# Rework of the kernel tail: hidden variance, output normalisation and stores of the last two token blocks across all engines

A Trainium2 kernel in raw Bass, reviewed for correctness before it was run.

## The reference

~~~python
import numpy as np
import jax
import jax.numpy as jnp
def _softmax(x, axis=-1):
    return jax.nn.softmax(x, axis=axis)
def _gelu(x):
    return jax.nn.gelu(x, approximate=True)
def _silu(x):
    return jax.nn.silu(x)
def _sigmoid(x):
    return jax.nn.sigmoid(x)
def _layernorm(x, axis=-1, eps=1e-05):
    m = jnp.mean(x, axis=axis, keepdims=True)
    v = jnp.var(x, axis=axis, keepdims=True)
    return (x - m) / jnp.sqrt(v + eps)
def _scatter_add(tgt, idx, src, axis=0):
    return tgt.at[idx].add(src)
def _segment_sum(src, seg, n):
    return jax.ops.segment_sum(src, seg, n)
kernel_name = 'mk_seq_postln_d1_jaxref_r4_7253f3'
def setup_inputs(seed: int=0):
    np.random.seed(seed)
    _w = jnp.asarray
    def _L0_attn_setup():
        import jax, jax.numpy as jnp
        import numpy as np
        B, N, C, H = (4, 2048, 256, 16)
        D = C // H
        EPS = 1e-05
        key = jax.random.key(seed)
        ks = jax.random.split(key, 10)
        s = 1.0 / np.sqrt(C)
        return {'x': jax.random.normal(ks[0], (B, N, C), jnp.float32), 'Wq': jax.random.uniform(ks[1], (C, C), jnp.float32, -s, s), 'bq': jax.random.uniform(ks[2], (C,), jnp.float32, -s, s), 'Wk': jax.random.uniform(ks[3], (C, C), jnp.float32, -s, s), 'bk': jax.random.uniform(ks[4], (C,), jnp.float32, -s, s), 'Wv': jax.random.uniform(ks[5], (C, C), jnp.float32, -s, s), 'bv': jax.random.uniform(ks[6], (C,), jnp.float32, -s, s), 'Wo': jax.random.uniform(ks[7], (C, C), jnp.float32, -s, s), 'bo': jax.random.uniform(ks[8], (C,), jnp.float32, -s, s), 'ln_g': jnp.ones((C,), jnp.float32), 'ln_b': jnp.zeros((C,), jnp.float32)}
    _L0_attn_in = _L0_attn_setup()
    def _L0_ffn_setup():
        import jax, jax.numpy as jnp
        import numpy as np
        LN_EPS = 1e-05
        def layer_norm(x, g, b):
            mu = jnp.mean(x, axis=-1, keepdims=True)
            var = jnp.mean(jnp.square(x - mu), axis=-1, keepdims=True)
            return (x - mu) * jax.lax.rsqrt(var + LN_EPS) * g + b
        def ternary_quant(w):
            scale = 1.0 / jnp.clip(jnp.mean(jnp.abs(w)), 1e-05)
            wq = jnp.clip(jnp.round(w * scale), -1.0, 1.0) / scale
            return w + jax.lax.stop_gradient(wq - w)
        key = jax.random.key(seed)
        ks = jax.random.split(key, 3)
        dim, hidden = (256, 1024)
        B, S = (8, 256)
        x = jax.random.normal(ks[0], (B, S, dim), dtype=jnp.float32)
        w1 = jax.random.normal(ks[1], (hidden, dim), dtype=jnp.float32) * 0.02
        w2 = jax.random.normal(ks[2], (dim, hidden), dtype=jnp.float32) * 0.02
        return {'x': x, 'ln1_g': jnp.ones((dim,), jnp.float32), 'ln1_b': jnp.zeros((dim,), jnp.float32), 'w1': w1, 'b1': jnp.zeros((hidden,), jnp.float32), 'ln2_g': jnp.ones((hidden,), jnp.float32), 'ln2_b': jnp.zeros((hidden,), jnp.float32), 'w2': w2, 'b2': jnp.zeros((dim,), jnp.float32)}
    _L0_ffn_in = _L0_ffn_setup()
    _d = {'L0_attn_x': _L0_attn_in['x'], 'L0_attn_Wq': _L0_attn_in['Wq'], 'L0_attn_bq': _L0_attn_in['bq'], 'L0_attn_Wk': _L0_attn_in['Wk'], 'L0_attn_bk': _L0_attn_in['bk'], 'L0_attn_Wv': _L0_attn_in['Wv'], 'L0_attn_bv': _L0_attn_in['bv'], 'L0_attn_Wo': _L0_attn_in['Wo'], 'L0_attn_bo': _L0_attn_in['bo'], 'L0_attn_ln_g': _L0_attn_in['ln_g'], 'L0_attn_ln_b': _L0_attn_in['ln_b'], 'L0_ffn_ln1_g': _L0_ffn_in['ln1_g'], 'L0_ffn_ln1_b': _L0_ffn_in['ln1_b'], 'L0_ffn_w1': _L0_ffn_in['w1'], 'L0_ffn_b1': _L0_ffn_in['b1'], 'L0_ffn_ln2_g': _L0_ffn_in['ln2_g'], 'L0_ffn_ln2_b': _L0_ffn_in['ln2_b'], 'L0_ffn_w2': _L0_ffn_in['w2'], 'L0_ffn_b2': _L0_ffn_in['b2']}
    _x0 = _d['L0_attn_x']
    _d['L0_attn_x'] = jax.random.normal(jax.random.fold_in(jax.random.key(seed), 1), (8, 1024, 256), dtype=_x0.dtype)
    del _x0
    return _d
def reference(L0_attn_x, L0_attn_Wq, L0_attn_bq, L0_attn_Wk, L0_attn_bk, L0_attn_Wv, L0_attn_bv, L0_attn_Wo, L0_attn_bo, L0_attn_ln_g, L0_attn_ln_b, L0_ffn_ln1_g, L0_ffn_ln1_b, L0_ffn_w1, L0_ffn_b1, L0_ffn_ln2_g, L0_ffn_ln2_b, L0_ffn_w2, L0_ffn_b2):
    def _L0_attn_ref(x, Wq, bq, Wk, bk, Wv, bv, Wo, bo, ln_g, ln_b):
        import jax, jax.numpy as jnp
        import numpy as np
        B, N, C, H = (4, 2048, 256, 16)
        D = C // H
        EPS = 1e-05
        b, n, c = x.shape
        q = x @ Wq.T + bq
        k = x @ Wk.T + bk
        v = x @ Wv.T + bv
        split = lambda z: z.reshape(b, n, H, D).transpose(0, 2, 1, 3)
        q, k, v = (split(q), split(k), split(v))
        q = jax.nn.softmax(q, axis=-1)
        k = jax.nn.softmax(k, axis=-2)
        state = jnp.einsum('bhnd,bhne->bhde', k, v)
        out = jnp.einsum('bhnd,bhde->bhne', q, state)
        out = out.transpose(0, 2, 1, 3).reshape(b, n, c)
        mu = out.mean(-1, keepdims=True)
        var = out.var(-1, keepdims=True)
        out = (out - mu) * jax.lax.rsqrt(var + EPS) * ln_g + ln_b
        return out @ Wo.T + bo
    def _L0_ffn_ref(x, ln1_g, ln1_b, w1, b1, ln2_g, ln2_b, w2, b2):
        import jax, jax.numpy as jnp
        import numpy as np
        LN_EPS = 1e-05
        def layer_norm(x, g, b):
            mu = jnp.mean(x, axis=-1, keepdims=True)
            var = jnp.mean(jnp.square(x - mu), axis=-1, keepdims=True)
            return (x - mu) * jax.lax.rsqrt(var + LN_EPS) * g + b
        def ternary_quant(w):
            scale = 1.0 / jnp.clip(jnp.mean(jnp.abs(w)), 1e-05)
            wq = jnp.clip(jnp.round(w * scale), -1.0, 1.0) / scale
            return w + jax.lax.stop_gradient(wq - w)
        h = layer_norm(x, ln1_g, ln1_b)
        h = jnp.einsum('bsd,hd->bsh', h, ternary_quant(w1)) + b1
        h = jax.nn.gelu(h, approximate=False)
        h = layer_norm(h, ln2_g, ln2_b)
        out = jnp.einsum('bsh,dh->bsd', h, ternary_quant(w2)) + b2
        return out
    x = L0_attn_x
    x = _layernorm(x + _L0_attn_ref(x, L0_attn_Wq, L0_attn_bq, L0_attn_Wk, L0_attn_bk, L0_attn_Wv, L0_attn_bv, L0_attn_Wo, L0_attn_bo, L0_attn_ln_g, L0_attn_ln_b), axis=-1)
    x = _layernorm(x + _L0_ffn_ref(x, L0_ffn_ln1_g, L0_ffn_ln1_b, L0_ffn_w1, L0_ffn_b1, L0_ffn_ln2_g, L0_ffn_ln2_b, L0_ffn_w2, L0_ffn_b2), axis=-1)
    return x
_drawn_inputs = setup_inputs
def setup_inputs(seed=0):
    import zlib
    import numpy as np
    out = dict(_drawn_inputs(seed))
    spreads = {'L0_attn_ln_g': (1.0, 0.2),
     'L0_attn_ln_b': (0.0, 0.1),
     'L0_ffn_ln1_g': (1.0, 0.2),
     'L0_ffn_ln1_b': (0.0, 0.1),
     'L0_ffn_b1': (0.0, 0.1),
     'L0_ffn_ln2_g': (1.0, 0.2),
     'L0_ffn_ln2_b': (0.0, 0.1),
     'L0_ffn_b2': (0.0, 0.1)}
    factors = {'L0_attn_bq': 8.0, 'L0_attn_bk': 8.0}
    for name, (base, spread) in spreads.items():
        noise = np.random.default_rng([zlib.crc32(name.encode()), seed]).standard_normal(out[name].shape)
        drawn = base * np.exp(spread * noise) if base else spread * noise
        out[name] = jnp.asarray(drawn.astype(out[name].dtype))
    for name, factor in factors.items():
        out[name] = (out[name] * factor).astype(out[name].dtype)
    return out
~~~

## The kernel before

This version passed the check below.

Parts that the change does not touch are left out, as marked.

~~~python
from contextlib import ExitStack
import numpy as np
import concourse.bass as bass
from concourse import mybir
F32 = mybir.dt.float32
F32R = mybir.dt.float32r
ALU = mybir.AluOpType
ACT = mybir.ActivationFunctionType
AX_X = mybir.AxisListType.X
P = 128
EPS = 1e-5
ROUNDER = 1.5 * 2.0 ** 23
VEC = {}
_at = 0
for _name, _n in (("bk", 2), ("ln_g", 2), ("ln_b", 2), ("ln1_g", 2), ("ln1_b", 2),
                  ("b1", 8), ("ln2_g", 8), ("ln2_b", 8)):
    VEC[_name] = (_at, _n)
    _at += _n
NVEC = _at
SEEDED = (0, 1)
ATTEND_AT = (2, 3, 2, 0, 3, 2, 0, 3)
ROW = {"bq": 0, "bv": 1, "bo": 2, "b2": 3}
# ... lines 23 to 25 left out
def both_halves(nc, x_tok, x_first, x_chan, wq, wk, wv, wo, w1, w2, vecs_d, rows_d, ident_d, mask_d, x1_scratch, out):
    NB, _, T, C = x_tok.shape
    N = T * P
    CH = C // P
    D = 16
    HEADS = C // D
    PAIRS = T // 2
    GROUP = 4
    NG = T // GROUP
    HALF = N // 2
    QUART = N // 4
    SPARKS = 11
    F = w1.shape[2]
    FC = F // P
    RW = C + P
    TB = 4
    TOK = TB * P
    NK = NB * T // TB
    RING = 4
    FIRST_AT = (9, 10, 12, 15, 16, 17, 18, 19)
    HT_AT = (0, 2)
    SUM_AT = 25
    USES = FC + CH + 1
    DEPTH = 4
    POOL_SQ = 6
    PIECES = 2
    XB = 4
    assert NB % 2 == 0 and CH == 2 and T == 8 and T == 2 * TB and FC == 8
    with ExitStack() as ctx:
        def sb(name, shape, dt=F32):
            return ctx.enter_context(nc.sbuf_tensor(name, shape, dt))
        def sem(name):
            return ctx.enter_context(nc.semaphore(name))
        ring = ctx.enter_context(nc.psum_tensor("ring", [P, 4, 512], F32))
        ff_yps = ctx.enter_context(nc.psum_tensor("qps_sps_aps_then_y", [P, TB, 512], F32))
# ... lines 61 to 106 left out
        znm = sb("znm", [P, T])
        zss = sb("zss", [P, T])
        veZ = sb("veZ", [P, T])
        vaZ = sb("vaZ", [P, T])
        inv_c = sb("inv_c", [P, T])
        eps = sb("eps", [P, T])
        rsZ = sb("rsZ", [P, T])
        nmr = sb("nmr", [P, T])
        nhalf = sb("nhalf", [P, T])
        fence = sb("fence", [P, 1])
        last_var = sb("last_var", [P, T])
        l_root = sb("l_root", [P, 2, TB])
        tern_bias = sb("tern_bias", [P, 3])
        spark = sb("spark", [P, 1])
        ff_xn = sb("ff_xn", [P, TB, C])
        ff_g_hi = sb("ff_g_hi", [P, FC], F32R)
        ff_flat, ff_g_safe, ff_g_all, ff_g_inv, ff_rho, ff_sig = (sb(n, [P, FC]) for n in
                                                ("ff_flat", "ff_g_safe", "ff_g_all", "ff_g_inv", "ff_rho", "ff_sig"))
        ff_gain1 = sb("ff_gain1", [P, CH])
        ff_rs1 = sb("ff_rs1", [P, TB])
        ff_bnZ, ff_mvZ, ff_veZ, ff_rsZ = sb("ff_bnZ", [P, TB, 6]), sb("ff_mvZ", [P, TB, 2]), sb("ff_veZ", [P, TB]), sb("ff_rsZ", [P, TB])
        ff_nmr = sb("ff_nmr", [P, TB])
        ff_sums = sb("ff_sums", [P, TB])
        ff_nmu = sb("ff_nmu", [P, TB])
        ff_msq = sb("ff_msq", [P, TB])
# ... lines 132 to 136 left out
        def dying(name, shape, dt=F32):
            return early.enter_context(nc.sbuf_tensor(name, shape, dt))
# ... lines 139 to 190 left out
        pt_tr, pt_hi_ok, pt_lo_ok = (sem(s) for s in ("pt_tr", "pt_hi_ok", "pt_lo_ok"))
        et_tr, et_hi_ok, et_lo_ok = (sem(s) for s in ("et_tr", "et_hi_ok", "et_lo_ok"))
        q_seed = sem("q_seed")
        xe_mm, xe_ok = (sem(s) for s in ("xe_mm", "xe_ok"))
        e_inv, s_mm, s_norm, s_mask, s_sum, s_mean = (
            sem(s) for s in ("e_inv", "s_mm", "s_norm", "s_mask", "s_sum", "s_mean"))
        st_tr, st_ok = (sem(s) for s in ("st_tr", "st_ok"))
        m_mm, m_cent, r_hi_ok, r_lo_ok = (sem(s) for s in ("m_mm", "m_cent", "r_hi_ok", "r_lo_ok"))
        ap_mm, a_stat, a_var, a_eps, a_rstd = (sem(s) for s in ("ap_mm", "a_stat", "a_var", "a_eps", "a_rstd"))
        y_out = sem("y_out")
        z_ok, z_mean, z_sq, z_var, z_eps, z_rstd, z_fin, x1_ok = (
            sem(s) for s in ("z_ok", "z_mean", "z_sq", "z_var", "z_eps", "z_rstd", "z_fin", "x1_ok"))
        l_diag_ok, l_centred, l_hidden_root, l_hidden_inv, l_root_ok = (
            sem(n) for n in ("l_diag_ok", "l_centred", "l_hidden_root", "l_hidden_inv", "l_root_ok"))
        x1_out = sem("x1_out")
        f_one, f_two = sem("f_one"), sem("f_two")
        ff_x1_in = [sem(f"ff_x1_in{n}") for n in range(XB)]
        ff_g_step, ff_w2_ok, ff_s_ok, ff_gain_ok = sem("ff_g_step"), sem("ff_w2_ok"), sem("ff_s_ok"), sem("ff_gain_ok")
        ff_n_rstd, ff_n_ok = sem("ff_n_rstd"), sem("ff_n_ok")
        ff_x1c_ok = sem("ff_x1c_ok")
        ff_ht_tr, ff_ht_hi_ok, ff_ht_lo_ok = (sem(s) for s in ("ff_ht_tr", "ff_ht_hi_ok", "ff_ht_lo_ok"))
        ff_h_mm, ff_gelu_ok, ff_hi_ok, ff_lo_ok, ff_sq_ok = (sem(s) for s in ("ff_h_mm", "ff_gelu_ok", "ff_hi_ok", "ff_lo_ok", "ff_sq_ok"))
        ff_y_mm = sem("ff_y_mm")
        ff_sum_p, ff_sum_d = sem("ff_sum_p"), sem("ff_sum_d")
        ff_r_tr, ff_r_sum, ff_r_mean, ff_r_sq, ff_r_var, ff_r_eps, ff_r_rstd = (
# ... lines 216 to 220 left out
        P_ADDS = POOL_SQ - 1
        D_ADDS = FC - POOL_SQ
# ... lines 223 to 251 left out
        def ff_ht_bank(k, c):
            return ring[:, (USES * k + HT_AT[c]) % RING]
        def ff_sum_bank(k):
            return ring[:, (USES * k + SUM_AT) % RING]
        l_diag = zjunk[:, 0:TB, 0:P]
        block = ctx.enter_context(nc.Block())
        @block.sync
        def _(sp):
# ... lines 260 to 288 left out
                    else:
                        sp.dma_start(x1_scratch[b, :, gs, 0:C], z_last[:, gs]).then_inc(x1_out, 16)
            def ff_load(k):
                n = C if k // 2 == NB - 1 else C + 1
                sp.dma_start(ff_x1[:, k % XB, :, 0:n], x1_scratch[k // 2, :, (k % 2) * TB:(k % 2 + 1) * TB, 0:n]
                             ).then_inc(ff_x1_in[k % XB], 16)
            def ff_load_over(k):
                sp.wait_ge(ff_n_ok, TB * (k - XB + 1))
                sp.wait_ge(ff_x1c_ok, PIECES * (k - XB + 1))
                ff_load(k)
            def ff_store(k):
                dst = out[k // 2, :, (k % 2) * TB:(k % 2 + 1) * TB]
                sp.wait_ge(ff_o_ok, TB * (k + 1))
                sp.dma_start(dst, ff_z[:, k % 2]).then_inc(ff_o_out[k % 2], 16)
            chan_load(2)
            sp.dma_start(wv_full[:], wv).then_inc(w_in[2], 16)
            sp.dma_start(ident[:], ident_d).then_inc(m_in, 16)
            sp.dma_start(mask[:], mask_d).then_inc(m_in, 16)
            sp.dma_start(rows[:, 1:], rows_d[:, 1:]).then_inc(rows_in, 16)
            for b in range(NB):
                if b >= 1:
                    chan_load(b + 2)
                store(b - 2)
                if b == 4:
                    sp.wait_ge(f_tern, 4)
# ... lines 314 to 322 left out
                ff_load(k)
            store(NB - 2)
            ff_load_over(XB)
            store(NB - 1)
            sp.wait_ge(x1_out, 16 * NG * NB)
            for k in range(1, NK):
                if k >= 2:
                    ff_store(k - 2)
                if k + XB < NK:
                    ff_load_over(k + XB)
            ff_store(NK - 2)
            for g in range(2):
                sp.wait_ge(l_act, g + 2)
                if g == 1:
                    sp.wait_ge(l_dve, 1)
                sp.dma_start(out[NB - 1, :, T - TB + 2 * g:T - TB + 2 * g + 2], ff_z[:, (NK - 1) % 2, 2 * g:2 * g + 2]
                             ).then_inc(ff_o_out[(NK - 1) % 2], 16)
            sp.wait_ge(ff_o_out[0], 8 * NK)
            sp.wait_ge(ff_o_out[1], 8 * NK + 16)
        @block.gpsimd
        def _(pool):
            nc.gpsimd.memset(nhalf[:], -0.5).then_inc(half_ok, 1)
            for n, value in enumerate((ROUNDER + 1.0, 2.0, -1.0)):
                nc.gpsimd.memset(tern_bias[:, n:n + 1], value).then_inc(half_ok, 1)
            def chan_lo(b, c):
                if not 1 <= b < NB:
                    return
# ... lines 350 to 364 left out
            def tok_c(b, g):
# ... lines 366 to 371 left out
                nc.gpsimd.tensor_tensor(xt[:, b % 2, ts], xt[:, b % 2, ts],
                                        c_row[:].rearrange("p (o c) -> p o c", o=1).to_broadcast([P, GROUP, C]),
                                        ALU.add).then_inc(xt_c_ok, 1)
                pool.wait_ge(xt_c_ok, NG * b + g + 1)
            def q_normalise(b, g):
# ... lines 377 to 384 left out
            def attention_rstd(b, g):
# ... lines 386 to 388 left out
                pool.wait_ge(a_var, T * b + GROUP * (g + 1))
                nc.gpsimd.tensor_tensor(veA[:, gs], mvA[:, gs, 1], eps[:, gs], ALU.add).then_inc(a_eps, 1)
                pool.wait_ge(a_eps, NG * b + g + 1)
                nc.gpsimd.tensor_tensor(rsA[:, gs], veA[:, gs], nhalf[:, gs], ALU.pow).then_inc(a_rstd, 1)
            def norm_rstd(b, g):
                if not 0 <= b < NB:
# ... lines 395 to 397 left out
                pool.wait_ge(z_sq, T * b + GROUP * (g + 1))
                nc.gpsimd.tensor_tensor(vaZ[:, gs], zss[:, gs], inv_c[:, gs], ALU.mult).then_inc(z_var, 1)
                pool.wait_ge(z_var, n)
                nc.gpsimd.tensor_tensor(veZ[:, gs], vaZ[:, gs], eps[:, gs], ALU.add).then_inc(z_eps, 1)
                pool.wait_ge(z_eps, n)
                nc.gpsimd.tensor_tensor(rsZ[:, gs], veZ[:, gs], nhalf[:, gs], ALU.pow).then_inc(z_rstd, 1)
                pool.wait_ge(z_rstd, n)
                nc.gpsimd.tensor_tensor(nmr[:, gs], znm[:, gs], rsZ[:, gs], ALU.mult).then_inc(z_fin, 1)
                nc.gpsimd.tensor_tensor(vaZ[:, gs], vaZ[:, gs], rsZ[:, gs], ALU.mult).then_inc(z_fin, 1)
                pool.wait_ge(z_fin, 4 * n - 2)
                nc.gpsimd.tensor_tensor(vaZ[:, gs], vaZ[:, gs], rsZ[:, gs], ALU.mult).then_inc(z_fin, 1)
                pool.wait_ge(z_fin, 4 * n - 1)
                var = last_var[:, gs] if b == NB - 1 else z[:, gs, C]
                nc.gpsimd.tensor_tensor(var, vaZ[:, gs], eps[:, gs], ALU.add).then_inc(z_fin, 1)
            def ternary_round(n, first):
                pool.wait_ge(f_scale, n + 1)
# ... lines 414 to 417 left out
            def ff_norm_rstd(k):
# ... lines 419 to 423 left out
                if k // 2 == NB - 1:
                    pool.wait_ge(z_fin, 4 * NG * NB)
                    var = last_var[:, (k % 2) * TB:(k % 2 + 1) * TB]
                nc.gpsimd.tensor_tensor(ff_rs1[:], var, nhalf[:, 0:TB], ALU.pow).then_inc(ff_n_rstd, 1)
            def ff_hidden_rstd(k):
                if not 0 <= k < NK:
                    return
                pool.wait_ge(ff_r_eps, k + 1)
                wait_for(pool, ff_z_ok, TB * k)
                nc.gpsimd.tensor_tensor(ff_rsH[:], ff_var[:], nhalf[:, 0:TB], ALU.pow).then_inc(ff_r_rstd, 1)
            def ff_mean_square(k):
                if not 0 <= k < NK:
                    return
                pool.wait_ge(ff_r_mean, k + 1)
                wait_for(pool, ff_r_var, k)
                nc.gpsimd.tensor_tensor(ff_msq[:], ff_nmu[:], ff_nmu[:], ALU.mult).then_inc(ff_r_sq, 1)
            def ff_out_rstd(k):
                if not 0 <= k < NK:
                    return
                pool.wait_ge(ff_z_var, TB * (k + 1))
                nc.gpsimd.tensor_tensor(ff_veZ[:], ff_mvZ[:, :, 1], eps[:, 0:TB], ALU.add).then_inc(ff_z_eps, 1)
                pool.wait_ge(ff_z_eps, k + 1)
                wait_for(pool, ff_o_ok, TB * k)
                nc.gpsimd.tensor_tensor(ff_rsZ[:], ff_veZ[:], nhalf[:, 0:TB], ALU.pow).then_inc(ff_z_rstd, 1)
            def ff_keep_residual(k, piece):
# ... lines 449 to 457 left out
                nc.gpsimd.tensor_tensor(ff_x1c[:, k % 2, ts], ff_x1[:, k % XB, ts, 0:C],
                                        ff_c_row[:].rearrange("p (o c) -> p o c", o=1).to_broadcast([P, n, C]),
                                        ALU.add).then_inc(ff_x1c_ok, 1)
            def ff_square_sum(k, m):
                if not 0 <= k < NK:
                    return
                pool.wait_ge(ff_sq_ok, FC * k + m + 1)
                if m > 1:
                    pool.wait_ge(ff_sum_p, P_ADDS * k + m - 1)
                else:
                    wait_for(pool, ff_sum_d, D_ADDS * k)
                a = ff_sq[:, 0] if m == 1 else ff_accp[:]
                nc.gpsimd.tensor_tensor(ff_accp[:], a, ff_sq[:, m], ALU.add).then_inc(ff_sum_p, 1)
            nc.gpsimd.memset(inv_c[:], 1.0 / C).then_inc(half_ok, 1)
            nc.gpsimd.memset(eps[:], EPS).then_inc(half_ok, 1)
            pool.wait_ge(half_ok, 6)
            pool.wait_ge(first_hi_ok, 4)
            nc.gpsimd.tensor_tensor(xc_lo[0][:, :, first_cols(3)], first_raw(3), xc_hi[0][:, :, first_cols(3)].bitcast(F32),
                                    ALU.subtract).then_inc(second_lo_ok, 1)
            pool.wait_ge(second_lo_ok, 1)
            pool.wait_ge(w_high[1], 1)
# ... lines 479 to 554 left out
                ff_out_rstd(k - 4)
                ff_square_sum(k - 2, 5)
                ff_norm_rstd(k + 1)
                ff_keep_residual(k - 1, 0)
                ff_keep_residual(k - 1, 1)
                ff_square_sum(k - 1, 1)
                ff_mean_square(k - 2)
                ff_square_sum(k - 1, 2)
                ff_hidden_rstd(k - 2)
                ff_square_sum(k - 1, 3)
            ff_square_sum(NK - 1, 4)
            ff_out_rstd(NK - 3)
            for m in range(5, FC):
                ff_square_sum(NK - 1, m)
            ff_out_rstd(NK - 2)
            ff_mean_square(NK - 1)
        @block.scalar
        def _(act):
            def chan_hi(b):
                if not 1 <= b < NB:
                    return
                if b == 1:
                    act.wait_ge(second_in, 16)
                else:
                    act.wait_ge(xc_in, 16 * (b - 1))
                    act.wait_ge(k_mm, CH * (b - 1))
                nc.scalar.copy(xc_hi[b % 2][:], ek[:] if b == 1 else xc[:]).then_inc(xc_hi_ok, 1)
            def weight_high(n):
# ... lines 583 to 959 left out
            ff_square_and_high(NK - 1, 3)
            ff_square_and_high(NK - 1, 4)
            ff_gelu(NK - 1, 5)
            ff_gelu(NK - 1, 6)
            ff_square_and_high(NK - 1, 5)
            ff_square_and_high(NK - 1, 6)
            ff_gelu(NK - 1, 7)
            ff_square_and_high(NK - 1, 7)
            nc.scalar.activation(spark[:], eps[:, 0:1], ACT.Sqrt)
            ff_normalise_out(NK - 3, (0, 1, 2, 3))
            act.wait_ge(ff_r_mean, NK)
            for t in range(TB):
                nc.scalar.activation(l_diag[:, t], ident[:], ACT.Copy, scale=ff_nmu[:, t:t + 1]).then_inc(l_diag_ok, 1)
            act.wait_ge(ff_r_eps, NK)
            nc.scalar.activation(l_root[:, 0], ff_var[:], ACT.Sqrt).then_inc(l_hidden_root, 1)
            ff_normalise_out(NK - 2, (0, 1, 2, 3))
            def last_root(g):
                act.wait_ge(ff_z_var, TB * (NK - 1) + 2 * g + 2)
                nc.scalar.activation(l_root[:, 1, 2 * g:2 * g + 2], l_mv[:, 2 * g:2 * g + 2, 1], ACT.Sqrt, bias=eps[:, 0:1]
                                     ).then_inc(l_root_ok, 1)
            def last_normalise(n):
                act.wait_ge(l_nmr, n // 2 + 1)
                nc.scalar.activation(ff_z[:, (NK - 1) % 2, n], ff_z[:, (NK - 1) % 2, n], ACT.Identity,
                                     bias=l_shift[:, n:n + 1], scale=l_rs[:, n:n + 1]).then_inc(l_act, 1)
            last_root(0)
            last_normalise(0)
            last_normalise(1)
            last_root(1)
            last_normalise(2)
        @block.vector
        def _(dve):
            nc.vector.memset(ones[:], 1.0).then_inc(consts, 1)
            nc.vector.memset(part[:].bitcast(F32), 2.0 / P).then_inc(consts, 1)
            def split_lo(out, full, hi):
                return nc.vector.tensor_tensor(out, full, hi.bitcast(F32), ALU.subtract)
            def weight_low(n):
                dve.wait_ge(w_high[n], 1)
                w = w_raw[:, n].rearrange("p a c -> p (a c)")
                hi, lo = (v[:, n].rearrange("p a c -> p (a c)") for v in (w_hi, w_lo))
                split_lo(lo, w, hi).then_inc(w_ready[n], 1)
# ... lines 1000 to 1010 left out
            def q_centre(b, v):
# ... lines 1012 to 1014 left out
                nc.vector.tensor_tensor(
                    qw[b % 2][:, 2 * v:2 * v + 2].rearrange("p t (h d) -> p (t h) d", d=D),
                    q_bank(v).rearrange("p (h d) -> p h d", d=D),
                    qmx[:, v % 2].rearrange("p (h o) -> p h o", o=1).to_broadcast([P, 2 * HEADS, D]),
                    ALU.subtract).then_inc(q_sub, 1)
            def q_denominator(b, g):
                if not 0 <= b < NB:
                    return
                dve.wait_ge(q_exp, NG * b + g + 1)
                nc.vector.tensor_reduce(qsum[:, g], qw[b % 2][:, g * GROUP:(g + 1) * GROUP].rearrange(
                    "p t (h d) -> p (t h) d", d=D), AX_X, ALU.add).then_inc(q_sum, 1)
            def q_inverse(b, g):
                if not 0 <= b < NB:
# ... lines 1028 to 1043 left out
            def folded_bias():
# ... lines 1045 to 1048 left out
                nc.vector.scalar_tensor_tensor(
                    out=bias1[:], in0=bsum[:], scalar=wstep[:, 0:1],
                    in1=vecs[:, VEC["b1"][0]:VEC["b1"][0] + FC], op0=ALU.mult, op1=ALU.add).then_inc(f_out, 1)
            def folded_rows():
                dve.wait_ge(f_rows, 1)
                nc.vector.tensor_scalar(ff_u_row[:], qps[:, 0:C], wstep[:, 1:2], None, ALU.mult).then_inc(f_out, 1)
                nc.vector.scalar_tensor_tensor(
                    out=ff_c_row[:], in0=qps[:, C:2 * C], scalar=wstep[:, 1:2], in1=rows[:, ROW["b2"]],
                    op0=ALU.mult, op1=ALU.add).then_inc(f_out, 1)
            def k_maximum(b, c):
                if not 0 <= b < NB:
                    return
                dve.wait_ge(k_mm, CH * b + c + 1)
                nc.vector.tensor_reduce(kmx[:, c:c + 1], ring[:, 2 * c:2 * c + 2].rearrange(
                    "p a n -> p (a n)"), AX_X, ALU.max).then_inc(k_max, 1)
                dve.wait_ge(k_max, CH * b + c + 1)
                nc.vector.tensor_scalar(kbm[:, c:c + 1], kmx[:, c:c + 1], vec("bk", c), None, ALU.add
# ... lines 1066 to 1069 left out
            def state(b):
# ... lines 1071 to 1074 left out
                for c in range(CH):
                    nc.vector.scalar_tensor_tensor(
                        out=s_f[:, c], in0=sps[:, c * C + c * P:c * C + (c + 1) * P], scalar=einv[:, c:c + 1],
                        in1=rows[:, ROW["bv"], c * P:(c + 1) * P], op0=ALU.mult, op1=ALU.add).then_inc(s_norm, 1)
                dve.wait_ge(s_norm, CH * (b + 1))
                for c in range(CH):
# ... lines 1081 to 1083 left out
                for c in range(CH):
                    s0, s1 = s_cols(c)
                    nc.vector.tensor_reduce(srow[:, c:c + 1], r_f[:, c, s0:s1], AX_X, ALU.add).then_inc(s_sum, 1)
                dve.wait_ge(s_sum, CH * (b + 1))
                nc.vector.tensor_scalar(nmean[:], srow[:], -1.0 / C, None, ALU.mult).then_inc(s_mean, 1)
            def projected(b):
                if not 0 <= b < NB:
# ... lines 1091 to 1149 left out
            def ff_split_gain():
# ... lines 1151 to 1165 left out
                dve.wait_ge(ff_g_step, 8)
                nc.vector.tensor_scalar(ff_sig[:], ff_flat[:], -1.0 / F, None, ALU.mult).then_inc(ff_g_step, 1)
            def ff_sum_columns():
                dve.wait_ge(ff_g_step, 9)
                nc.vector.tensor_copy(ff_w2[:, :, C], ff_sig[:]).then_inc(ff_s_ok, 1)
                dve.wait_ge(ff_s_ok, 1)
                nc.vector.tensor_tensor(ff_w2[:, :, C + 1], ff_sig[:], ff_w2[:, :, C].bitcast(F32), ALU.subtract
                                        ).then_inc(ff_s_ok, 1)
            def ff_norm_apply(k, ts):
                if not 0 <= k < NK:
                    return
# ... lines 1177 to 1181 left out
            def ff_ht_low(k, c):
# ... lines 1183 to 1185 left out
                nc.vector.scalar_tensor_tensor(
                    out=ff_ht_lo[:, k % 2, c], in0=ff_ht_bank(k, c), scalar=ff_gain1[:, c:c + 1],
                    in1=ff_ht_hi[:, k % 2, c].bitcast(F32), op0=ALU.mult, op1=ALU.subtract).then_inc(ff_ht_lo_ok, 1)
            def ff_act_low(k, m):
                if not 0 <= k < NK:
                    return
                dve.wait_ge(ff_hi_ok, FC * k + m + 1)
                nc.vector.scalar_tensor_tensor(
                    out=ff_a_lo[:, m % DEPTH], in0=ff_bank(k, m), scalar=ff_rho[:, m:m + 1],
                    in1=ff_a_hi[:, m % DEPTH].bitcast(F32), op0=ALU.mult, op1=ALU.subtract).then_inc(ff_lo_ok, 1)
            def ff_square_sum(k, m):
                if not 0 <= k < NK:
                    return
                dve.wait_ge(ff_sq_ok, FC * k + m + 1)
                wait_for(dve, ff_r_tr, k)
                if k == 0:
                    dve.wait_ge(xe_mm, NB)
                nc.vector.tensor_tensor(ff_accd[:], ff_sq[:, m - 1], ff_sq[:, m], ALU.add).then_inc(ff_sum_d, 1)
            def ff_square_total(k):
                if not 0 <= k < NK:
                    return
                dve.wait_ge(ff_sum_d, D_ADDS * (k + 1) - 1)
                dve.wait_ge(ff_sum_p, P_ADDS * (k + 1))
                nc.vector.tensor_tensor(ff_accd[:], ff_accd[:], ff_accp[:], ALU.add).then_inc(ff_sum_d, 1)
            def ff_hidden_mean(k):
                if not 0 <= k < NK:
                    return
                dve.wait_ge(ff_y_mm, FC * (k + 1))
                nc.vector.tensor_reduce(ff_nmu[:], ff_yps[:, :, C:C + 2], AX_X, ALU.add).then_inc(ff_r_mean, 1)
                dve.wait_ge(ff_r_mean, k + 1)
            def ff_centre_y(k, ts):
                if not 0 <= k < NK:
                    return
                for t in ts:
                    nc.vector.scalar_tensor_tensor(
                        out=ff_yc[:, t], in0=ff_u_row[:], scalar=ff_nmu[:, t:t + 1], in1=ff_yps[:, t, 0:C],
                        op0=ALU.mult, op1=ALU.add).then_inc(ff_yc_ok, 1)
            def ff_hidden_stats(k):
                if not 0 <= k < NK:
                    return
                dve.wait_ge(ff_r_tr, k + 1)
                nc.vector.tensor_reduce(ff_sums[:], ff_sum_bank(k).rearrange("p (t n) -> p t n", n=P), AX_X, ALU.add
                                        ).then_inc(ff_r_sum, 1)
                dve.wait_ge(ff_r_sum, k + 1)
                dve.wait_ge(ff_r_sq, k + 1)
                nc.vector.scalar_tensor_tensor(out=ff_var[:], in0=ff_sums[:], scalar=1.0 / F, in1=ff_msq[:],
                                               op0=ALU.mult, op1=ALU.subtract).then_inc(ff_r_var, 1)
                dve.wait_ge(ff_r_var, k + 1)
                nc.vector.tensor_scalar(ff_var[:], ff_var[:], 0.0, EPS, ALU.max, ALU.add).then_inc(ff_r_eps, 1)
            def ff_residual_free(k):
                if not 0 <= k < NK:
                    return
                dve.wait_ge(ff_r_rstd, k + 1)
                dve.wait_ge(ff_yc_ok, TB * (k + 1))
                wait_for(dve, ff_o_out[k % 2], 16 * (k // 2))
            def ff_residual(k, ts):
                if not 0 <= k < NK:
                    return
                for t in ts:
                    dve.wait_ge(ff_x1c_ok, PIECES * k + t * PIECES // TB + 1)
                    nc.vector.scalar_tensor_tensor(
                        out=ff_z[:, k % 2, t], in0=ff_yc[:, t], scalar=ff_rsH[:, t:t + 1], in1=ff_x1c[:, k % 2, t],
                        op0=ALU.mult, op1=ALU.add).then_inc(ff_z_ok, 1)
            def ff_out_stats(k, ts):
                if not 0 <= k < NK:
                    return
                for t in ts:
                    dve.wait_ge(ff_z_ok, TB * k + t + 1)
                    nc.vector.bn_stats(ff_bnZ[:, t], ff_z[:, k % 2, t]).then_inc(ff_z_stat, 1)
            def ff_out_variance(k):
                if not 0 <= k < NK:
                    return
                dve.wait_ge(ff_z_stat, TB * (k + 1))
                nc.vector.memset(fence[:], 0.0)
                for t in range(TB):
                    nc.vector.bn_aggr(ff_mvZ[:, t], ff_bnZ[:, t]).then_inc(ff_z_var, 1)
            def last_hidden_inverse():
                dve.wait_ge(l_hidden_root, 1)
                wait_for(dve, ff_z_ok, TB * (NK - 1))
                nc.vector.reciprocal(ff_rsH[:], l_root[:, 0]).then_inc(l_hidden_inv, 1)
            def last_residual(ts):
                dve.wait_ge(l_hidden_inv, 1)
                wait_for(dve, ff_o_out[(NK - 1) % 2], 16 * ((NK - 1) // 2))
                for t in ts:
                    dve.wait_ge(l_centred, t + 1)
                    dve.wait_ge(ff_x1c_ok, PIECES * (NK - 1) + t * PIECES // TB + 1)
                    nc.vector.scalar_tensor_tensor(
                        out=ff_z[:, (NK - 1) % 2, t], in0=ff_yps[:, t, 0:C], scalar=ff_rsH[:, t:t + 1],
                        in1=ff_x1c[:, (NK - 1) % 2, t], op0=ALU.mult, op1=ALU.add).then_inc(ff_z_ok, 1)
            def last_variance(g):
                dve.wait_ge(ff_z_stat, TB * (NK - 1) + 2 * g + 2)
                nc.vector.memset(fence[:], 0.0)
                for n in range(2 * g, 2 * g + 2):
                    nc.vector.bn_aggr(l_mv[:, n], ff_bnZ[:, n]).then_inc(ff_z_var, 1)
            def last_shift(g):
                ts = slice(2 * g, 2 * g + 2)
                dve.wait_ge(l_root_ok, g + 1)
                nc.vector.reciprocal(l_rs[:, ts], l_root[:, 1, ts]).then_inc(l_rstd, 1)
                dve.wait_ge(l_rstd, g + 1)
                nc.vector.scalar_tensor_tensor(out=l_shift[:, ts], in0=l_mv[:, ts, 0], scalar=-1.0, in1=l_rs[:, ts],
                                               op0=ALU.mult, op1=ALU.mult).then_inc(l_nmr, 1)
            def ff_out_shift(k):
                if not 0 <= k < NK:
                    return
                dve.wait_ge(ff_z_rstd, k + 1)
                wait_for(dve, ff_o_ok, TB * k)
                nc.vector.scalar_tensor_tensor(out=ff_nmr[:], in0=ff_mvZ[:, :, 0], scalar=-1.0, in1=ff_rsZ[:],
                                               op0=ALU.mult, op1=ALU.mult).then_inc(ff_z_nmr, 1)
            def folded_rows_out():
                dve.wait_ge(rows_mm, 1)
                nc.vector.tensor_copy(u_row[:], sps[:, 0:C]).then_inc(rows_ok, 1)
                nc.vector.tensor_tensor(c_row[:], aps[:, 0, 0:C], rows[:, ROW["bo"]], ALU.add).then_inc(rows_ok, 1)
            dve.wait_ge(w_in[0], 16)
            nc.vector.tensor_copy(w_hi[:, 0].rearrange("p a c -> p (a c)"), w_raw[:, 0].rearrange("p a c -> p (a c)")
# ... lines 1300 to 1488 left out
                ff_hidden_stats(k)
            ff_out_stats(NK - 3, (2, 3))
            ff_act_low(NK - 1, 3)
            ff_act_low(NK - 1, 4)
            ff_out_variance(NK - 3)
            ff_residual_free(NK - 2)
            ff_residual(NK - 2, (0, 1))
            ff_act_low(NK - 1, 5)
            ff_residual(NK - 2, (2, 3))
            ff_act_low(NK - 1, 6)
            ff_out_shift(NK - 3)
            ff_act_low(NK - 1, 7)
            ff_out_stats(NK - 2, (0, 1))
            ff_out_stats(NK - 2, (2, 3))
            ff_out_variance(NK - 2)
            ff_hidden_mean(NK - 1)
            ff_hidden_stats(NK - 1)
            ff_out_shift(NK - 2)
            last_hidden_inverse()
            last_residual((0, 1))
            ff_out_stats(NK - 1, (0, 1))
            last_variance(0)
            last_residual((2, 3))
            last_shift(0)
            ff_out_stats(NK - 1, (2, 3))
            last_variance(1)
            last_shift(1)
            dve.wait_ge(l_nmr, 2)
            nc.vector.tensor_scalar(ff_z[:, (NK - 1) % 2, 3], ff_z[:, (NK - 1) % 2, 3], l_rs[:, 3:4], l_shift[:, 3:4],
                                    ALU.mult, ALU.add).then_inc(l_dve, 1)
        @block.tensor
        def _(pe):
            pe.wait_ge(consts, 2)
            for n in range(SPARKS):
                nc.tensor.matmul(ring[:, 0], part[:], part[:].rearrange("p (o n) -> p o n", o=1).to_broadcast([P, 4, P]),
                                 start=True, stop=True)
            pe.wait_ge(w_ready[0], 1)
            def folded_wo_rows():
                pe.wait_ge(w_scaled, 2 * CH)
                for dst, src in ((sps[:, 0:C], wo_full), (aps[:, 0, 0:C], lnb_wo[:])):
                    for c in range(CH):
                        last = nc.tensor.matmul(dst, ones[:], src[:, c], start=(c == 0), stop=(c == CH - 1))
# ... lines 1531 to 1703 left out
            def e_transposes(b, n):
# ... lines 1705 to 1713 left out
                last.then_inc(et_tr, 1)
            def ff_bank_free(k, m):
                pe.wait_ge(ff_hi_ok, FC * k + m + 1)
                pe.wait_ge(ff_lo_ok, FC * k + m + 1)
# ... lines 1718 to 1726 left out
                    pe.wait_ge(et_lo_ok, PAIRS * (NB - 1) + 4)
                if c == 0:
                    if k >= 2:
                        ff_bank_free(k - 2, 6)
                else:
                    if k >= 1:
                        ff_bank_free(k - 1, 0)
                for t in range(TB):
                    last = nc.tensor.transpose(ff_ht_bank(k, c)[:, t * P:(t + 1) * P], ff_xn[:, t, c * P:(c + 1) * P],
                                               ident[:])
                last.then_inc(ff_ht_tr, 1)
            def ff_sum_transposes(k):
                if not 0 <= k < NK:
                    return
                if k < NK - 1:
                    pe.wait_ge(ff_sum_d, D_ADDS * (k + 1))
                    ff_bank_free(k + 1, 1)
                else:
                    pe.wait_ge(ff_sum_p, P_ADDS * k + FC - 1)
                    ff_bank_free(k, 5)
                acc = ff_accd if k < NK - 1 else ff_accp
                for t in range(TB):
                    last = nc.tensor.transpose(ff_sum_bank(k)[:, t * P:(t + 1) * P], acc[:, t * P:(t + 1) * P],
                                               ident[:])
                last.then_inc(ff_r_tr, 1)
            def ff_first(k, m):
                if not 0 <= k < NK:
                    return
                if m == 0:
                    pe.wait_ge(ff_ht_hi_ok, CH * (k + 1))
                    pe.wait_ge(ff_ht_lo_ok, CH * (k + 1))
                    if k >= 1:
                        ff_bank_free(k - 1, 4)
                elif m == 1:
                    if k < 1:
                        pe.wait_ge(ff_ht_lo_ok, CH * k + 2)
                    else:
# ... lines 1764 to 1947 left out
                ff_second(k, 1)
                ff_second(k, 2)
                ff_first(k, 7)
                ff_first(k + 1, 0)
                ff_second(k, 3)
                ff_first(k + 1, 1)
                ff_second(k, 4)
                ff_second(k, 5)
                ff_transposes(k + 2, 0)
                ff_first(k + 1, 2)
                ff_second(k, 6)
                ff_second(k, 7)
            for t in range(TB):
                pe.wait_ge(l_diag_ok, t + 1)
                nc.tensor.matmul(ff_yps[:, t, 0:C], l_diag[:, t], ff_u_row[:], start=False, stop=True, skip_group_check=True
                                 ).then_inc(l_centred, 1)
_INS = ["x_tok", "x_first", "x_chan", "wq", "wk", "wv", "wo", "w1", "w2", "vecs", "rows", "ident", "mask"]
def program(nc, a, out):
    NB, _, T, C = a["x_tok"].shape
    x1 = nc.dram_tensor("x1_scratch", (NB, P, T, C + 1), F32, kind="Internal").ap()
    with ExitStack() as ctx:
        both_halves(nc, a["x_tok"], a["x_first"], a["x_chan"], a["wq"], a["wk"], a["wv"], a["wo"], a["w1"], a["w2"],
                    a["vecs"], a["rows"], a["ident"], a["mask"], x1, out)
def kernel(**inputs):
    import concourse.bacc as _bacc
# ... lines 1973 to 1975 left out
    B, N, C = x.shape
    T = N // P
# ... lines 1978 to 2000 left out
    a = {n: nc.dram_tensor(f"in_{n}_dram", arrays[f"in_{n}_dram"].shape, F32, kind="ExternalInput").ap()
         for n in _INS}
    out = nc.dram_tensor("out_0_dram", (B, P, T, C), F32, kind="ExternalOutput").ap()
# ... lines 2004 to 2007 left out
~~~

## The change

The change shortens the serial chain after the last feed-forward matmul. Hidden square sums of the last block now use the same Pool/Vector split as other blocks, and four one-column matmuls against `ones` replace the transposes and reduction. GpSimd normalises block `NK - 2` in place, which frees Scalar and Vector for the last block. In that last block, tiles 0 and 1 take mean and variance from accumulator outputs, tiles 2 and 3 keep `bn_stats`, and the final scaling alternates between Scalar and Vector.

~~~diff
--- before.py
+++ after.py
@@ -115,8 +115,9 @@
         nhalf = sb("nhalf", [P, T])
         fence = sb("fence", [P, 1])
         last_var = sb("last_var", [P, T])
         l_root = sb("l_root", [P, 2, TB])
+        l_sum, l_nm, l_ss = sb("l_sum", [P, 2]), sb("l_nm", [P, 2]), sb("l_ss", [P, 2])
         tern_bias = sb("tern_bias", [P, 3])
         spark = sb("spark", [P, 1])
         ff_xn = sb("ff_xn", [P, TB, C])
         ff_g_hi = sb("ff_g_hi", [P, FC], F32R)
@@ -199,8 +200,9 @@
         ap_mm, a_stat, a_var, a_eps, a_rstd = (sem(s) for s in ("ap_mm", "a_stat", "a_var", "a_eps", "a_rstd"))
         y_out = sem("y_out")
         z_ok, z_mean, z_sq, z_var, z_eps, z_rstd, z_fin, x1_ok = (
             sem(s) for s in ("z_ok", "z_mean", "z_sq", "z_var", "z_eps", "z_rstd", "z_fin", "x1_ok"))
+        l_prev_ok, l_mean, l_sq = sem("l_prev_ok"), sem("l_mean"), sem("l_sq")
         l_diag_ok, l_centred, l_hidden_root, l_hidden_inv, l_root_ok = (
             sem(n) for n in ("l_diag_ok", "l_centred", "l_hidden_root", "l_hidden_inv", "l_root_ok"))
         x1_out = sem("x1_out")
         f_one, f_two = sem("f_one"), sem("f_two")
@@ -297,9 +299,12 @@
                 sp.wait_ge(ff_x1c_ok, PIECES * (k - XB + 1))
                 ff_load(k)
             def ff_store(k):
                 dst = out[k // 2, :, (k % 2) * TB:(k % 2 + 1) * TB]
-                sp.wait_ge(ff_o_ok, TB * (k + 1))
+                if k == NK - 2:
+                    sp.wait_ge(l_prev_ok, TB)
+                else:
+                    sp.wait_ge(ff_o_ok, TB * (k + 1))
                 sp.dma_start(dst, ff_z[:, k % 2]).then_inc(ff_o_out[k % 2], 16)
             chan_load(2)
             sp.dma_start(wv_full[:], wv).then_inc(w_in[2], 16)
             sp.dma_start(ident[:], ident_d).then_inc(m_in, 16)
@@ -331,11 +336,10 @@
                 if k + XB < NK:
                     ff_load_over(k + XB)
             ff_store(NK - 2)
             for g in range(2):
-                sp.wait_ge(l_act, g + 2)
-                if g == 1:
-                    sp.wait_ge(l_dve, 1)
+                sp.wait_ge(l_act, g + 1)
+                sp.wait_ge(l_dve, g + 1)
                 sp.dma_start(out[NB - 1, :, T - TB + 2 * g:T - TB + 2 * g + 2], ff_z[:, (NK - 1) % 2, 2 * g:2 * g + 2]
                              ).then_inc(ff_o_out[(NK - 1) % 2], 16)
             sp.wait_ge(ff_o_out[0], 8 * NK)
             sp.wait_ge(ff_o_out[1], 8 * NK + 16)
@@ -563,12 +567,15 @@
                 ff_hidden_rstd(k - 2)
                 ff_square_sum(k - 1, 3)
             ff_square_sum(NK - 1, 4)
             ff_out_rstd(NK - 3)
-            for m in range(5, FC):
-                ff_square_sum(NK - 1, m)
+            ff_square_sum(NK - 1, 5)
+            ff_mean_square(NK - 1)
             ff_out_rstd(NK - 2)
-            ff_mean_square(NK - 1)
+            pool.wait_ge(ff_z_rstd, NK - 1)
+            for t in range(TB):
+                nc.gpsimd.tensor_scalar(ff_z[:, NK % 2, t], ff_z[:, NK % 2, t], ff_mvZ[:, t, 0:1], ff_rsZ[:, t:t + 1],
+                                        ALU.subtract, ALU.mult).then_inc(l_prev_ok, 1)
         @block.scalar
         def _(act):
             def chan_hi(b):
                 if not 1 <= b < NB:
@@ -968,24 +975,27 @@
             nc.scalar.activation(spark[:], eps[:, 0:1], ACT.Sqrt)
             ff_normalise_out(NK - 3, (0, 1, 2, 3))
             act.wait_ge(ff_r_mean, NK)
             for t in range(TB):
+                if t == TB - 1:
+                    act.wait_ge(ff_r_eps, NK)
+                    nc.scalar.activation(l_root[:, 0], ff_var[:], ACT.Sqrt).then_inc(l_hidden_root, 1)
                 nc.scalar.activation(l_diag[:, t], ident[:], ACT.Copy, scale=ff_nmu[:, t:t + 1]).then_inc(l_diag_ok, 1)
-            act.wait_ge(ff_r_eps, NK)
-            nc.scalar.activation(l_root[:, 0], ff_var[:], ACT.Sqrt).then_inc(l_hidden_root, 1)
-            ff_normalise_out(NK - 2, (0, 1, 2, 3))
-            def last_root(g):
-                act.wait_ge(ff_z_var, TB * (NK - 1) + 2 * g + 2)
-                nc.scalar.activation(l_root[:, 1, 2 * g:2 * g + 2], l_mv[:, 2 * g:2 * g + 2, 1], ACT.Sqrt, bias=eps[:, 0:1]
-                                     ).then_inc(l_root_ok, 1)
+            def last_squares():
+                act.wait_ge(l_mean, 1)
+                for t in range(2):
+                    nc.scalar.activation(ff_xn[:, t], ff_z[:, (NK - 1) % 2, t], ACT.Square, bias=l_nm[:, t:t + 1],
+                                         accum_out=l_ss[:, t:t + 1]).then_inc(l_sq, 1)
             def last_normalise(n):
                 act.wait_ge(l_nmr, n // 2 + 1)
                 nc.scalar.activation(ff_z[:, (NK - 1) % 2, n], ff_z[:, (NK - 1) % 2, n], ACT.Identity,
                                      bias=l_shift[:, n:n + 1], scale=l_rs[:, n:n + 1]).then_inc(l_act, 1)
-            last_root(0)
+            last_squares()
+            act.wait_ge(l_sq, 2)
+            nc.scalar.activation(l_root[:, 1, 0:2], l_ss[:], ACT.Sqrt, bias=eps[:, 0:1], scale=1.0 / C).then_inc(l_root_ok, 1)
             last_normalise(0)
-            last_normalise(1)
-            last_root(1)
+            act.wait_ge(ff_z_var, TB * (NK - 1) + 2)
+            nc.scalar.activation(l_root[:, 1, 2:4], l_mv[:, 2:4, 1], ACT.Sqrt, bias=eps[:, 0:1]).then_inc(l_root_ok, 1)
             last_normalise(2)
         @block.vector
         def _(dve):
             nc.vector.memset(ones[:], 1.0).then_inc(consts, 1)
@@ -1262,29 +1272,37 @@
             def last_hidden_inverse():
                 dve.wait_ge(l_hidden_root, 1)
                 wait_for(dve, ff_z_ok, TB * (NK - 1))
                 nc.vector.reciprocal(ff_rsH[:], l_root[:, 0]).then_inc(l_hidden_inv, 1)
-            def last_residual(ts):
-                dve.wait_ge(l_hidden_inv, 1)
-                wait_for(dve, ff_o_out[(NK - 1) % 2], 16 * ((NK - 1) // 2))
-                for t in ts:
-                    dve.wait_ge(l_centred, t + 1)
-                    dve.wait_ge(ff_x1c_ok, PIECES * (NK - 1) + t * PIECES // TB + 1)
-                    nc.vector.scalar_tensor_tensor(
-                        out=ff_z[:, (NK - 1) % 2, t], in0=ff_yps[:, t, 0:C], scalar=ff_rsH[:, t:t + 1],
-                        in1=ff_x1c[:, (NK - 1) % 2, t], op0=ALU.mult, op1=ALU.add).then_inc(ff_z_ok, 1)
-            def last_variance(g):
-                dve.wait_ge(ff_z_stat, TB * (NK - 1) + 2 * g + 2)
-                nc.vector.memset(fence[:], 0.0)
-                for n in range(2 * g, 2 * g + 2):
-                    nc.vector.bn_aggr(l_mv[:, n], ff_bnZ[:, n]).then_inc(ff_z_var, 1)
-            def last_shift(g):
+            def last_hidden_variance():
+                dve.wait_ge(ff_r_tr, NK)
+                dve.wait_ge(ff_r_sq, NK)
+                nc.vector.scalar_tensor_tensor(out=ff_var[:], in0=ff_sum_bank(NK - 1)[:, 0:TB], scalar=1.0 / F,
+                                               in1=ff_msq[:], op0=ALU.mult, op1=ALU.subtract).then_inc(ff_r_var, 1)
+                dve.wait_ge(ff_r_var, NK)
+                nc.vector.tensor_scalar(ff_var[:], ff_var[:], 0.0, EPS, ALU.max, ALU.add).then_inc(ff_r_eps, 1)
+            def last_residual(t):
+                if t == 0:
+                    dve.wait_ge(l_hidden_inv, 1)
+                    wait_for(dve, ff_o_out[(NK - 1) % 2], 16 * ((NK - 1) // 2))
+                dve.wait_ge(l_centred, t + 1)
+                dve.wait_ge(ff_x1c_ok, PIECES * (NK - 1) + t * PIECES // TB + 1)
+                total = {"accum_out": l_sum[:, t:t + 1]} if t < 2 else {}
+                nc.vector.scalar_tensor_tensor(
+                    out=ff_z[:, (NK - 1) % 2, t], in0=ff_yps[:, t, 0:C], scalar=ff_rsH[:, t:t + 1],
+                    in1=ff_x1c[:, (NK - 1) % 2, t], op0=ALU.mult, op1=ALU.add, **total).then_inc(ff_z_ok, 1)
+            def last_means():
+                dve.wait_ge(ff_z_ok, TB * (NK - 1) + 2)
+                nc.vector.tensor_scalar(l_nm[:], l_sum[:], -1.0 / C, None, ALU.mult).then_inc(l_mean, 1)
+            def last_inverse(g):
                 ts = slice(2 * g, 2 * g + 2)
                 dve.wait_ge(l_root_ok, g + 1)
                 nc.vector.reciprocal(l_rs[:, ts], l_root[:, 1, ts]).then_inc(l_rstd, 1)
                 dve.wait_ge(l_rstd, g + 1)
-                nc.vector.scalar_tensor_tensor(out=l_shift[:, ts], in0=l_mv[:, ts, 0], scalar=-1.0, in1=l_rs[:, ts],
-                                               op0=ALU.mult, op1=ALU.mult).then_inc(l_nmr, 1)
+            def last_normalise(t):
+                dve.wait_ge(l_nmr, t // 2 + 1)
+                nc.vector.tensor_scalar(ff_z[:, (NK - 1) % 2, t], ff_z[:, (NK - 1) % 2, t], l_rs[:, t:t + 1],
+                                        l_shift[:, t:t + 1], ALU.mult, ALU.add).then_inc(l_dve, 1)
             def ff_out_shift(k):
                 if not 0 <= k < NK:
                     return
                 dve.wait_ge(ff_z_rstd, k + 1)
@@ -1497,26 +1515,34 @@
             ff_residual(NK - 2, (2, 3))
             ff_act_low(NK - 1, 6)
             ff_out_shift(NK - 3)
             ff_act_low(NK - 1, 7)
-            ff_out_stats(NK - 2, (0, 1))
+            ff_square_sum(NK - 1, 7)
+            ff_square_total(NK - 1)
+            ff_out_stats(NK - 2, (0,))
+            ff_hidden_mean(NK - 1)
+            ff_out_stats(NK - 2, (1,))
+            last_hidden_variance()
             ff_out_stats(NK - 2, (2, 3))
             ff_out_variance(NK - 2)
-            ff_hidden_mean(NK - 1)
-            ff_hidden_stats(NK - 1)
-            ff_out_shift(NK - 2)
             last_hidden_inverse()
-            last_residual((0, 1))
-            ff_out_stats(NK - 1, (0, 1))
-            last_variance(0)
-            last_residual((2, 3))
-            last_shift(0)
+            last_residual(0)
+            last_residual(1)
+            last_means()
+            last_residual(2)
+            last_residual(3)
             ff_out_stats(NK - 1, (2, 3))
-            last_variance(1)
-            last_shift(1)
-            dve.wait_ge(l_nmr, 2)
-            nc.vector.tensor_scalar(ff_z[:, (NK - 1) % 2, 3], ff_z[:, (NK - 1) % 2, 3], l_rs[:, 3:4], l_shift[:, 3:4],
-                                    ALU.mult, ALU.add).then_inc(l_dve, 1)
+            last_inverse(0)
+            nc.vector.tensor_tensor(l_shift[:, 0:2], l_nm[:], l_rs[:, 0:2], ALU.mult).then_inc(l_nmr, 1)
+            dve.wait_ge(ff_z_stat, TB * NK - 2)
+            nc.vector.memset(fence[:], 0.0)
+            for t in (2, 3):
+                nc.vector.bn_aggr(l_mv[:, t], ff_bnZ[:, t]).then_inc(ff_z_var, 1)
+            last_normalise(1)
+            last_inverse(1)
+            nc.vector.scalar_tensor_tensor(out=l_shift[:, 2:4], in0=l_mv[:, 2:4, 0], scalar=-1.0, in1=l_rs[:, 2:4],
+                                           op0=ALU.mult, op1=ALU.mult).then_inc(l_nmr, 1)
+            last_normalise(3)
         @block.tensor
         def _(pe):
             pe.wait_ge(consts, 2)
             for n in range(SPARKS):
@@ -1735,20 +1761,22 @@
                     last = nc.tensor.transpose(ff_ht_bank(k, c)[:, t * P:(t + 1) * P], ff_xn[:, t, c * P:(c + 1) * P],
                                                ident[:])
                 last.then_inc(ff_ht_tr, 1)
             def ff_sum_transposes(k):
-                if not 0 <= k < NK:
-                    return
-                if k < NK - 1:
-                    pe.wait_ge(ff_sum_d, D_ADDS * (k + 1))
-                    ff_bank_free(k + 1, 1)
-                else:
-                    pe.wait_ge(ff_sum_p, P_ADDS * k + FC - 1)
-                    ff_bank_free(k, 5)
-                acc = ff_accd if k < NK - 1 else ff_accp
+                if not 0 <= k < NK - 1:
+                    return
+                pe.wait_ge(ff_sum_d, D_ADDS * (k + 1))
+                ff_bank_free(k + 1, 1)
                 for t in range(TB):
-                    last = nc.tensor.transpose(ff_sum_bank(k)[:, t * P:(t + 1) * P], acc[:, t * P:(t + 1) * P],
+                    last = nc.tensor.transpose(ff_sum_bank(k)[:, t * P:(t + 1) * P], ff_accd[:, t * P:(t + 1) * P],
                                                ident[:])
+                last.then_inc(ff_r_tr, 1)
+            def last_square_sums():
+                pe.wait_ge(ff_sum_d, D_ADDS * NK)
+                ff_bank_free(NK - 1, 5)
+                for t in range(TB):
+                    last = nc.tensor.matmul(ff_sum_bank(NK - 1)[:, t:t + 1], ff_accd[:, t * P:(t + 1) * P], ones[:, 0:1],
+                                            start=(t == 0), stop=(t == TB - 1), skip_group_check=True)
                 last.then_inc(ff_r_tr, 1)
             def ff_first(k, m):
                 if not 0 <= k < NK:
                     return
@@ -1956,8 +1984,9 @@
                 ff_transposes(k + 2, 0)
                 ff_first(k + 1, 2)
                 ff_second(k, 6)
                 ff_second(k, 7)
+            last_square_sums()
             for t in range(TB):
                 pe.wait_ge(l_diag_ok, t + 1)
                 nc.tensor.matmul(ff_yps[:, t, 0:C], l_diag[:, t], ff_u_row[:], start=False, stop=True, skip_group_check=True
                                  ).then_inc(l_centred, 1)
~~~

## The check

The check is the build for the chip, then a run in the instruction-level simulator with its race detector on. The run must end, and the outputs must be finite and agree with the reference within bounds. The ways it can end:

A. it passes
B. a data race: two accesses to the same memory (SBUF, PSUM or DRAM) that nothing orders, a PSUM bank conflict among them
C. a semaphore race: a wait that different increments can meet, or an increment or clear that is not ordered with a wait and can change what the wait sees
D. deadlock or hang: instructions wait on each other for ever, whether the build finds the cycle, the simulator stops, or the run times out
E. NaN or inf turns up in an output or on the way
F. wrong values: finite, but they differ from the reference by more than the check allows
G. a read of memory that was never written or still holds another tile's data, or an access out of bounds
H. the build refuses the kernel: no space, an operand or instruction that the hardware rules do not allow, or a check of the builder such as low-precision accumulation
I. the chip stops the program with an error

## The review, before the run

Constants: NB=8, TB=4, NK=16, FC=8, P_ADDS=5, D_ADDS=2, USES=11. So `ff_z[:, NK % 2]` is slot 0, which belongs to block 14, and the last block uses slot 1.

**Square sums.** Pool now stops at m=5, so `ff_sum_p` ends at 80, exactly what `ff_square_total(NK - 1)` awaits. Vector adds squares 6 and 7 after `wait_for(dve, ff_r_tr, k)` (15), so the previous transposes have read `ff_accd`. The total brings `ff_sum_d` to 32, which `last_square_sums` awaits. Pool issues its m=5 add before `ff_mean_square(NK - 1)`, so there is no cycle. `ff_sum_transposes` now returns at NK-1, so `ff_r_tr` still ends at 16.

**PSUM.** The sum bank is (165+25)%4 = 2. If `ff_bank` follows `FIRST_AT` in the same way, its last user in block 15 is m=5 (182%4 = 2), and `ff_bank_free(NK - 1, 5)` covers it. The first matmul has `start`, which clears the bank's bits. The other three write disjoint columns with clear bits, so they overwrite. The PSUM page of the Trainium skill gives this as a sound idiom. Vector reads after `ff_r_tr`, and PE moves on to the `ff_yps` banks. `accd.T @ ones` is the per-token sum that the transpose and reduction gave.

**Hidden variance.** `ff_var` is overwritten after `ff_residual_free(NK - 2)` waited for `ff_r_rstd` 15, so Pool's read is over. Scalar takes the root before its fourth `l_diag`. That needs `ff_r_eps`, which needs only PE's sums and Pool's mean square, both issued earlier. The `l_diag` writes follow `ff_r_mean`, so the centring matmuls cannot hit the banks still being reduced.

**Block 14 on Pool.** `ff_z_var` 60 orders the residuals, `bn_stats` and `ff_mvZ` before the in-place `tensor_scalar`. `ff_z_rstd` reaches 15 after `ff_out_rstd(NK - 2)`, matching the wait. `ff_o_ok` now ends at 56, and the largest visible wait is 56, in that same call. The store awaits `l_prev_ok` 4. (x − mean)·rstd is the right order of operations.

**Tiles 0 and 1.** `last_means` awaits `ff_z_ok` 62 (60 + 2). `l_mean` releases the two Square instructions, `l_sq` 2 releases the root, and `l_root_ok` 1 releases the reciprocal. Vector's overwrite of tile 1 therefore follows Scalar's read of it. Vector re-reads `l_nm` ordered through `l_mean` → Scalar → `l_root_ok`. Root of (ss/C + eps) and shift of −mean·rs are correct.

**Tiles 2 and 3.** `ff_z_stat` is 60 + 2 = 62 = `TB * NK - 2`. `ff_z_var` reaches 62 and Scalar awaits 62. Vector reads `l_mv` again only after `l_root_ok` 2. `l_mv[:, 0:2]` is never written and never read.

**Stores.** `l_act` counts tiles 0 and 2, `l_dve` tiles 1 and 3. Each half waits for g+1 of both, which is right. Final DMA totals are 8·16 = 128 on slot 0 and 7·16 + 2·16 = 144 on slot 1. Vector's wait for 112 before reusing slot 1 is the seven earlier odd stores.

**Waiting cycles.** Scalar waits for `l_nmr` 1, then `ff_z_var` 62. Vector produces them in that order, and its second inverse needs only the Scalar root issued between. No cycle found.

**Scratch.** The Square output goes to `ff_xn`, last read by PE's transposes for block 15. Scalar's later waits for that block's matmuls put those reads in the past.

**Least trust.** `ones[:, 0:1]` is now read at the very end. Some tensors come from `dying`, and feed-forward storage reuses their space; the allocation of `ones` is in omitted lines. If it is one of those, that read can find another tensor's data. Smaller doubts are `accum_out` on `scalar_tensor_tensor` (the names `znm` and `zss` suggest the first half already uses such accumulators), `tensor_scalar` with pointer scalars on GpSimd, and room for three small tensors and three semaphores.

A 0.81, B 0.04, C 0.01, D 0.03, E 0.01, F 0.05, G 0.01, H 0.04, I 0.00

Forecast: A

## The result

The version passed the check. It also gave the right result on a Trainium2 chip.

## Why

The version passed the check and gave the right result on a Trainium2 chip. No trial with a part left out is shown, so each slip below is worked from the code and was not run.

**Pool's new order.** Vector now calls `last_hidden_variance()` before `ff_out_variance(NK - 2)`. The first waits at `dve.wait_ge(ff_r_sq, NK)`, and the second takes `ff_z_var` to 60. On Pool the change puts `ff_mean_square(NK - 1)`, which raises `ff_r_sq` to 16, ahead of `ff_out_rstd(NK - 2)`, which waits for `ff_z_var` 60. With Pool's old order kept, Pool would stand at `ff_z_var` 60 with the mean square behind it. Vector would stand at `ff_r_sq` 16 with the variance behind it: a deadlock (not run). Vector's reordering could not come without Pool's; Pool's new order with Vector's old one shows no such cycle.

**PE's order.** `last_square_sums()` stands before the loop that waits on `l_diag_ok`. Scalar's fourth `l_diag` comes after its `act.wait_ge(ff_r_eps, NK)`. That value comes from Vector, after `dve.wait_ge(ff_r_tr, NK)`. If the sums came after the loop, PE would wait for the fourth `l_diag`, Scalar for Vector, and Vector for the sums that PE had still to issue (not run).

**Square sums.** Pool makes five adds per block, so `ff_sum_p` ends at 80. `ff_square_total(NK - 1)` waits for 80 and takes `ff_sum_d` to 32, the value in `pe.wait_ge(ff_sum_d, D_ADDS * NK)`. Had Pool kept adding to m=7, it would have gone on writing `ff_accp` beyond the 80 at which Vector reads it (not run).

**One-column matmuls.** `start=(t == 0)` clears the written-bits of the bank once. By the PSUM page of the Trainium skill, the next three matmuls then find clear bits in their own columns and overwrite. With no `start` at all, the sums could add to data left in the bank where earlier matmuls had set the bits (not run).

**Block `NK - 2` on Pool.** `ff_out_rstd(NK - 2)` waits for `ff_z_var` 60. That is raised by `bn_aggr`, itself behind `ff_z_stat` 60, so Vector has finished reading `ff_z` slot 0. `pool.wait_ge(ff_z_rstd, NK - 1)` orders the `ff_rsZ` write before its use. The store now waits for `l_prev_ok` 4. Had it kept waiting for `ff_o_ok` 60, it would have hung: `ff_normalise_out(NK - 2)` is gone and the count stops at 56 (not run).

**Tiles 0 and 1.** `last_means()` waits for `ff_z_ok` 62, both accumulating residuals. The chain `l_mean`, `l_sq` 2, `l_root_ok` 1 then puts Vector's `last_normalise(1)` after Scalar's Square has read tile 1. Squares of (x − mean), scaled by 1/C inside the root, give the variance.

**Last stores.** `l_act` now counts tiles 0 and 2, and `l_dve` counts tiles 1 and 3. Each half store waits for g+1 of both. The old `l_act` target of 3 for g=1 would never be met by two increments (not run).

**`ff_xn` as scratch.** Scalar passed `act.wait_ge(ff_r_mean, NK)`. Vector raised that value after `ff_y_mm` reached 128, so PE was past the transposes of block 15.

What stays unsettled: where `ones` lives is in omitted lines, so the pass shows only that its late read was good. The error margin and any gain in time are not shown.

## On a chip

The accuracy of the Sqrt table feeds the last block's scaling, as it did before the change; the page "ScalarE: Activation LUTs" of the Trainium skill says the table only approximates and should be measured where precision matters. The run on the chip gave the right result, which settles it for the inputs of that run only.

## The review in hindsight

The forecast was right. The steps that decided it were the recounts: `ff_sum_p` 80, `ff_sum_d` 32, `ff_o_ok` ending at 56, and the split of the last tiles between `l_act` and `l_dve`.

One step is thin. Under "Waiting cycles" the review follows only Scalar and Vector. For Pool it says "Pool issues its m=5 add before `ff_mean_square(NK - 1)`, so there is no cycle", and later that the mean square is "issued earlier". It never sets Pool's swap of `ff_mean_square(NK - 1)` and `ff_out_rstd(NK - 2)` against Vector's new order of `last_hidden_variance()` and `ff_out_variance(NK - 2)`. That pairing is where the old order would have deadlocked, and the diff shows both sides. The place of `last_square_sums()` before the `l_diag_ok` loop carries the same kind of risk; there the review did trace the fourth `l_diag` through `ff_r_eps` to PE's sums, which it rightly says are issued earlier.

For `ff_xn` the review leaned on Scalar's waits in general. The printed `act.wait_ge(ff_r_mean, NK)` and `ff_y_mm` lines close that point directly.

## What to carry to other kernels

When a tail is reordered on one engine, list every wait that moved ahead of another and check the order of the matching increments on the engine that supplies them; a reordering on one engine may be safe only with a matching one on another. When work moves to another engine, recount the final value of each semaphore the old work raised, and find every wait that still expects the old total. When several small matmuls share a PSUM bank under one `start`, each for a sum of its own, check that the first one clears the bits and that the rest write disjoint columns.
